# A change to a kernel

A Trainium2 kernel in raw Bass. Each change is traced through the code before it is run; then its result is given, and at the end why.

## The inputs

From the reference program:

~~~python
kernel_name = 'mk_prb_d1_jaxref_r4_8a2246'
~~~

The reference program's inputs, by name, type and shape:

~~~text
L0_attn_x: float32 [8, 1024, 256]
L0_attn_Wq: float32 [256, 256]
L0_attn_bq: float32 [256]
L0_attn_Wk: float32 [256, 256]
L0_attn_bk: float32 [256]
L0_attn_Wv: float32 [256, 256]
L0_attn_bv: float32 [256]
L0_attn_Wo: float32 [256, 256]
L0_attn_bo: float32 [256]
L0_attn_head_gates: float32 [16]
L0_attn_rel_bias: float32 [255, 16]
L0_ffn_k0: bool [512, 1024]
L0_ffn_k1: bool [1024, 1024]
L0_ffn_k2: bool [1024, 256]
L0_ffn_s0: float32 []
L0_ffn_s1: float32 []
L0_ffn_s2: float32 []
~~~

## The kernel

This version passes the check below. Parts that the changes do not touch are left out, as marked.

~~~python
from contextlib import ExitStack
import concourse.bass as bass
from concourse import mybir
F32 = mybir.dt.float32
BF16 = mybir.dt.bfloat16
U8 = mybir.dt.uint8
ALU = mybir.AluOpType
ACT = mybir.ActivationFunctionType
P = 128
H, D = 16, 16
TOPK = 32
MAXPOS = 128
# ... lines 13 to 15 left out
HQ = 4
PD = 32
# ... lines 18 to 21 left out
    def hold(eng, sem, value):
        eng.wait_ge(sem, value)
        if not isinstance(value, int):
            eng.sem_inc(tick, 1)
    return hold
def attention_ffn_kernel(nc, x, Wq, bq, Wk, bk, Wv, bv, Wo, bo, gates, rel, k0, k1, k2, s0, s1, s2, out):
    B, T, C = x.shape
    F0, F1 = k0.shape[1], k1.shape[1]
    KB = T // P
    NCH = B * 2
    CH = T // 2
    CT = CH // P
    CK = C // P
    QUADS = H // HQ
    TILES = KB * HQ
    BW = BAND * P
    FV = T // 2 + 2 * P
    assert CK == 2 and H * D == C and F0 == 1024 and F1 == 1024
    fvec = nc.dram_tensor("fvec", [H, FV], F32).ap()
# ... lines 41 to 47 stand in the diff
    nc.disable_value_cache = True
    with ExitStack() as whole:
        def tensors(ctx):
# ... lines 51 to 53 left out
        sb, _, _ = tensors(whole)
        ident = sb("ident", [P, P])
        flip = sb("flip", [P, P], BF16)
        woT = sb("woT", [P, QUADS, C])
        w0 = sb("w0", [P, CK, F0], BF16)
        w1 = sb("w1", [P, F0 // P, F1], BF16)
        w2 = sb("w2", [P, F1 // P, C], BF16)
        scales = sb("scales", [P, 3])
        with ExitStack() as early:
            sbe, _, _ = tensors(early)
            wT = sbe("wT", [P, 3, CK, C])
# ... lines 65 to 73 left out
def setup(nc, makers, g):
    sb, psum, sem = makers
    x, Wq, bq, Wk, bk, Wv, bv, Wo, bo = (g[n] for n in ("x", "Wq", "bq", "Wk", "bk", "Wv", "bv", "Wo", "bo"))
    gates, rel, k0, k1, k2, s0, s1, s2 = (g[n] for n in ("gates", "rel", "k0", "k1", "k2", "s0", "s1", "s2"))
    ident, flip, woT, wT, w0, w1, w2 = (g[n] for n in ("ident", "flip", "woT", "wT", "w0", "w1", "w2"))
    bqk, bvB, boB, scales = (g[n] for n in ("bqk", "bvB", "boB", "scales"))
    fvec, toep, far_q, block_of_key = (g[n] for n in ("fvec", "toep", "far_q", "block_of_key"))
    C, T, KB, CK, QUADS, BW, FV = (g[n] for n in ("C", "T", "KB", "CK", "QUADS", "BW", "FV"))
# ... lines 82 to 101 left out
    ps_o = psum("ps_o", [P, QUADS, C])
# ... lines 103 to 117 left out
    with nc.Block() as block:
        @block.sync
        def _(sp):
# ... lines 121 to 148 left out
            sp.dma_start(block_of_key, onehot[:, :, :].rearrange("r b c -> r (b c)")).then_inc(far_out, 16)
            for s in range(3):
                sp.wait_ge(far_done, s + 1)
                sp.dma_start(far_q[s], f_wide[:, :, :, :].rearrange("r h i c -> r h (i c)")).then_inc(far_out, 16)
            sp.wait_ge(far_out, 64)
            sp.wait_ge(band_out, 16 * (H // 4))
# ... lines 155 to 225 left out
        def _(pe):
            pe.wait_ge(loaded, LOADS)
            pe.wait_ge(ident_done, 1)
            for w in range(3):
                for kk in range(CK):
                    for o in range(CK):
                        last = pe.transpose(ps_w[:, w, kk, o * P:(o + 1) * P],
                                            w_nat[:, w, o, kk * P:(kk + 1) * P], ident[:, :])
            last.then_inc(turned, 1)
            pe.wait_ge(wo_ready, CK)
            for q in range(QUADS):
                for o in range(CK):
                    last = pe.transpose(ps_o[:, q, o * P:(o + 1) * P],
                                        wo_pad[:, o, q * HQ:(q + 1) * HQ, :].rearrange("p h d -> p (h d)"),
                                        ident[:, :])
            last.then_inc(turned, 1)
        @block.scalar
        def _(act):
            act.wait_ge(turned, 1)
            for w in range(3):
                act.activation(wT[:, w, :, :], ps_w[:, w, :, :], ACT.Copy)
            act.wait_ge(turned, 2)
            for q in range(QUADS):
                act.activation(woT[:, q, :], ps_o[:, q, :], ACT.Copy)
# ... lines 250 to 256 stand in the diff
    xt = sb("xt", [P, CT, C])
    xbo = sb("xbo", [P, CT, C])
    xn = sb("xn", [P, CT, C])
    stats = sb("stats", [P, CT, 6])
    mv = sb("mv", [P, CT, 2])
    var = sb("var", [P, CT])
    std = sb("std", [P, CT])
    rstd = sb("rstd", [P, CT])
    newt = sb("newt", [P, CT])
    xnT = sb("xnT", [P, CK, CH])
# ... lines 267 to 273 stand in the diff
    x_in = sem("x_in")
    x_used = sem("x_used")
    var_ready = sem("var_ready")
# ... lines 277 to 280 left out
    xbo_ready = sem("xbo_ready")
# ... lines 282 to 291 left out
    hold = holder(sem("tick"))
    DVE_STEPS = CT + CT + 5 + 1
    def chunks(eng, body):
        body(0, True, False)
        with eng.Fori(1, NCH - 1) as c:
            body(c, False, False)
        body(NCH - 1, False, True)
    with nc.Block() as block:
        @block.sync
        def _(sp):
            def load_x(c):
# ... lines 303 to 309 stand in the diff
                    sp.wait_ge(x_used, 2 * (c + 1))
                    load_x(c + 1)
                for n in range(NP):
                    sp.wait_ge(parts_ready, c * NP + n + 1)
                    if n < CK:
                        dst = x_parts[c // 2].rearrange("p k s (h t) -> h k p s t", h=2)[c % 2, n]
                    else:
                        dst = (q_parts if n < 2 * CK else k_parts)[c // 2].rearrange(
# ... lines 318 to 324 stand in the diff
            for n in range(2):
                sp.wait_ge(parts_out[n], 16 * NCH * NP // 2)
            sp.wait_ge(v_out, 16 * NCH)
# ... lines 328 to 340 stand in the diff
                    if n < CK:
                        hold(pool, xnT_ready, CK * c + n + 1)
                        src = xnT[:, n, :]
# ... lines 344 to 349 left out
                    for s in range(3):
                        pool.tensor_copy(dst[:, s, :], src).then_inc(parts_ready if s == 2 else pool_step, 1)
                        if s < 2:
                            pool.wait_ge(pool_step, 2 * s + 1)
                            pool.tensor_tensor(left[:, s, :], src, dst[:, s, :], ALU.subtract)\
                                .then_inc(pool_step, 1)
                            src = left[:, s, :]
# ... lines 357 to 365 left out
        def _(dve):
            def norm(c):
# ... lines 368 to 377 left out
                dve.reciprocal(rstd[:, :], std[:, :]).then_inc(dve_step, 1)
                hold(dve, dve_step, base + 2 * CT + 1)
                dve.tensor_tensor(newt[:, :], rstd[:, :], rstd[:, :], ALU.mult).then_inc(dve_step, 1)
                hold(dve, dve_step, base + 2 * CT + 2)
                dve.tensor_tensor(newt[:, :], newt[:, :], var[:, :], ALU.mult).then_inc(dve_step, 1)
                hold(dve, dve_step, base + 2 * CT + 3)
                dve.tensor_scalar(newt[:, :], newt[:, :], -0.5, 1.5, ALU.mult, ALU.add).then_inc(dve_step, 1)
                hold(dve, dve_step, base + 2 * CT + 4)
                dve.tensor_tensor(rstd[:, :], rstd[:, :], newt[:, :], ALU.mult).then_inc(dve_step, 1)
                hold(dve, dve_step, base + 2 * CT + 5)
                for t in range(CT):
                    last = dve.tensor_scalar(xn[:, t, :], xt[:, t, :], mv[:, t, 0:1], rstd[:, t:t + 1],
                                             ALU.subtract, ALU.mult)
                    if t == CT - 1:
                        last.then_inc(xn_ready, 1)
                hold(dve, xn_ready, c + 1)
                dve.sem_inc(x_used, 1)
                dve.sem_inc(dve_step, 1)
            def body(c, first, last):
                if not first:
# ... lines 398 to 404 stand in the diff
                if not last:
# ... lines 406 to 412 stand in the diff
            def root(c):
                act.wait_ge(var_ready, c + 1)
                act.activation(std[:, :], var[:, :], ACT.Sqrt).then_inc(std_ready, 1)
            def body(c, first, last):
# ... lines 417 to 419 left out
                for kk in range(CK):
                    act.activation(xnT[:, kk, :], ps_x[:, kk, :], ACT.Copy).then_inc(xnT_ready, 1)
                for u in range(QK):
# ... lines 423 to 426 left out
                    act.activation(piece[:, u % 2, :], ps_wide[:, u % 2, :], ACT.Identity,
                                   bias=bqk[:, w, m:m + 1], scale=D ** -0.5 if w == 0 else 1.0)\
# ... lines 429 to 434 left out
        def _(pe):
            def body(c, first, last):
# ... lines 437 to 445 left out
                def wide(u, k, lhs, rhs):
                    if not (first and u < 2):
                        pe.wait_ge(wide_taken, c * QK + u - 1)
                    for n in range(k):
                        mm = pe.matmul(ps_wide[:, u % 2, :], lhs(n), rhs(n), start=(n == 0), stop=(n == k - 1))
                    mm.then_inc(wide_ready, 1)
                def slim(u, k, lhs, rhs):
                    if not (first and u < 2):
                        pe.wait_ge(slim_taken, c * CT + u - 1)
                    for n in range(k):
                        mm = pe.matmul(ps_slim[:, u % 2, 0:C], lhs(n), rhs(n), start=(n == 0), stop=(n == k - 1))
                    mm.then_inc(slim_ready, 1)
# ... lines 458 to 460 left out
                for t in range(CT):
                    slim(t, CK, lambda n: xnT[:, n, t * P:(t + 1) * P], lambda n: wT[:, 2, n, :])
            chunks(pe, body)
def attend(nc, makers, g):
# ... lines 465 to 472 stand in the diff
    FT = T // QUADS
# ... lines 474 to 487 stand in the diff
    rest = sb("rest", [P, 8 + 3 * CHUNKS])
    eighth = sb("eighth", [P, CHUNKS])
    unseen = sb("unseen", [P, 2])
    hides = sb("hides", [P, 2])
    hidden_sb = sb("hidden_sb", [1, 4])
    ones = sb("ones", [P, 1])
    e_sb = sb("e_sb", [P, 4, T])
    pT = sb("pT", [P, 2, HQ, KB, P])
    top = sb("top", [P, 4, TOPK])
    neg_max = sb("neg_max", [P, 4])
    den = sb("den", [P, 2, HQ])
    rden = sb("rden", [P, 2, HQ])
    rwide = sb("rwide", [P, HQ, PD])
    orT = sb("orT", [P, 2, P])
    attnT = sb("attnT", [P, 2, P])
    y = sb("y", [P, 2, C])
    acc = sb("acc", [P, 2, KB, C])
    ps_s = psum("ps_s", [P, 2, T])
# ... lines 506 to 512 stand in the diff
    h1 = sb("h1", [P, MT, 3, FT], BF16)
    hf = sb("hf", [P, 2, 2, FT])
# ... lines 515 to 518 left out
    ffn_taken = sem("ffn_taken")
    split_step = sem("split_step")
# ... lines 521 to 526 stand in the diff
    s_ready = sem("s_ready")
    s_taken = sem("s_taken")
# ... lines 529 to 532 left out
    hidden_ready = sem("hidden_ready")
    hidden_in = sem("hidden_in")
    ones_ready = sem("ones_ready")
    max_ready = sem("max_ready")
    neg_ready = sem("neg_ready")
    e_ready = sem("e_ready")
    p_ready = sem("p_ready")
    p_turned = sem("p_turned")
    pT_ready = sem("pT_ready")
    rden_ready = sem("rden_ready")
    rwide_ready = sem("rwide_ready")
    pv_ready = sem("pv_ready")
    pv_taken = sem("pv_taken")
    attn_ready = sem("attn_ready")
    y_ready = sem("y_ready")
    y_taken = sem("y_taken")
# ... lines 549 to 567 stand in the diff
        with eng.Fori(1, NQ) as q:
            for i in range(TILES):
                body(q, i, False)
        if lag:
            for i in range(lag):
                body(NQ, i, False)
    with nc.Block() as block:
        @block.sync
        def _(sp):
            def load_qk(b, hq, slot):
                h = HQ * hq
                for r, (a, c) in enumerate(PAIRS):
                    for dst, src, s in ((q_sb, q_parts, a), (k_sb, k_parts, c)):
                        sp.dma_start(dst[D * r:D * (r + 1), slot, :, :],
                                     src[b, s, h * D:(h + HQ) * D, :].rearrange("(j d) t -> d j t", d=D))\
                          .then_inc(qk_in, 16)
                sp.dma_start(q_sb[QROWS:K_ROWS, slot, :, :],
                             far_q[:, :, h:h + HQ, :].rearrange("s r j t -> (s r) j t")).then_inc(qk_in, 16)
            def load_band(hq):
                sp.dma_start(band[:, :, :, :].rearrange("p j s c -> p j (s c)"),
                             toep[HQ * hq:HQ * (hq + 1)].rearrange("h p c -> p h c")).then_inc(band_in, 16)
# ... lines 589 to 596 stand in the diff
            def store_acc(n, b, slot):
                hold(sp, acc_y, KB * (n + 1))
                hold(sp, acc_f, n + 1)
                sp.dma_start(out[b].rearrange("(t p) e -> p t e", p=P), acc[:, slot, :, :]).then_inc(out_sent, 16)
                hold(sp, out_sent, 16 * (n + 1))
            load_band(0)
            for s in range(3):
                sp.dma_start(k_sb[QROWS + KB * s:QROWS + KB * (s + 1), :, :, :].rearrange("r a j t -> r (a j) t"),
                             block_of_key.unsqueeze(1).broadcast_to([KB, 2 * HQ, T])).then_inc(once_in, 16)
            load_qk(0, 0, 0)
            load_xp(0, 0)
            load_v(0, 0)
            load_acc(0, 0)
            def quad(hq, b, new_heads, last_of_heads):
                n = hq * B + b
                first, last = hq == 0 and new_heads, hq == QUADS - 1 and last_of_heads
                nb, nh, slot = (0, hq + 1, B % 2) if last_of_heads else (b + 1, hq, (b + 1) % 2)
                if not first:
                    hold(sp, s_ready, n * TILES)
                    if new_heads:
                        load_band(hq)
                if not last:
                    hold(sp, qk_in, QK_IN * (n + 1))
# ... lines 620 to 628 stand in the diff
                    load_acc(nb, slot)
            for hq in range(QUADS):
                quad(hq, 0, True, False)
                with sp.Fori(1, B - 1) as b:
                    quad(hq, b, False, False)
                quad(hq, B - 1, False, True)
            store_acc(NQ - 1, B - 1, (NQ - 1) % 2)
        @block.tensor
        def _(pe):
            def scores(q, i):
                qi, j, slot = i // HQ, i % HQ, q % 2
                t = q * TILES + i
                ps = ps_s[:, i % 2, :]
                near = range(max(qi - 3, 0), min(qi + 2, KB))
                for half in range(2):
                    blocks = [k for k in near if k // 4 == half]
                    mm = pe.matmul(ps[:, half * 512:(half + 1) * 512],
# ... lines 646 to 648 left out
                    for s in range(3 if blocks else 0):
                        c = (blocks[0] - qi + 3) * P
                        w = len(blocks) * P
# ... lines 652 to 681 stand in the diff
                for half in range(2):
                    if not (isinstance(t, int) and t == 0):
                        pe.wait_ge(pT_ready, 2 * t - 1 + half)
                    for k in range(4 * half, 4 * half + 4):
                        tr = pe.transpose(ps_t[:, half, (k % 4) * P:(k % 4 + 1) * P],
                                          e_sb[:, i % 4, k * P:(k + 1) * P], ident[:, :])
                    tr.then_inc(p_turned, 1)
            def body(q, i, first):
                t = q * TILES + i
                over = isinstance(q, int) and q == NQ
                if not over:
                    if i == 0:
                        if first:
# ... lines 695 to 705 stand in the diff
                if not (first and i < 3) and not (over and i >= 3):
# ... lines 707 to 752 stand in the diff
                    if unit == HU:
                        act.wait_ge(h_ready, q * HU + HU)
                    elif unit >= 2:
                        act.wait_ge(h_ready, q * HU + unit - 1)
                    elif not first:
                        act.wait_ge(*((h_ready, q * HU - 1), (acc_f, q))[unit])
                    layer = 2 if unit == HU else unit // (MT // 2)
                    ins = act.activation(hf[:, hf_slot(unit), :, :], ps_f[:, :, :],
                                         ACT.Identity if layer == 2 else ACT.Relu,
                                         scale=scales[:, layer:layer + 1])
                    if unit < HU:
                        u = unit % (MT // 2)
# ... lines 765 to 781 stand in the diff
                        act.wait_ge(pv_ready, q * KB + (i - 12) // HQ + 1)
                    for half in range(2):
# ... lines 784 to 807 stand in the diff
            def body(q, i, first):
                t = q * TILES + i
                over = isinstance(q, int) and q == NQ
                if not over:
                    hold(pool, max_ready, t + 1)
                    if not (first and i < 4):
# ... lines 814 to 844 stand in the diff
                    hold(pool, ffn_taken, q * UNITS + unit + 1)
                    src = hf[:, hf_slot(unit), :, :]
                    if unit < HU:
                        u = unit % (MT // 2)
                        parts = [(h0, h1)[unit // (MT // 2)][:, 2 * u:2 * u + 2, s, :] for s in range(3)]
                        pool.tensor_tensor(parts[1], src, parts[0], ALU.subtract)
                        pool.tensor_tensor(src, src, parts[0], ALU.subtract).then_inc(split_step, 1)
                        pool.wait_ge(split_step, 1)
# ... lines 853 to 862 stand in the diff
            def part_of(s, c):
                n = (T // 4 - c + CHUNKS - 1) // CHUNKS
# ... lines 865 to 867 left out
            def exact(i):
                s, tp, w = s_sb[:, i % 4, :], top[:, i % 4, :], work[:, :]
# ... lines 870 to 877 left out
            def body(q, i, first):
                t = q * TILES + i
# ... lines 880 to 886 stand in the diff
                        if c is not None:
                            ins = dve.max(ranks(i, 1, 8)[:, :, c], part_of(s_sb[:, i % 4, :], c))
                            if c == 3 and picks:
# ... lines 890 to 897 stand in the diff
                    deep = cand[:, (i - 1) % 4, 0:8]
                    dve.wait_ge(cand_ready, 1)
# ... lines 900 to 904 left out
                    if over:
# ... lines 906 to 920 left out
                if masks:
                    hold(dve, hidden_in, t - 1)
                    hidden = dve.value_load(hidden_sb[0:1, (i - 2) % 4:(i - 2) % 4 + 1].bitcast(mybir.dt.int32))
                    with dve.If(hidden != 0):
                        exact(i - 2)
                    hold(dve, e_ready, t - 1)
                    e, s = e_sb[:, (i - 2) % 4, :], s_sb[:, (i - 2) % 4, :]
                    mp, j = ((i - 2) // HQ) % 2, (i - 2) % HQ
                    dve.scalar_tensor_tensor(out=e, in0=s, scalar=top[:, (i - 2) % 4, TOPK - 1:TOPK], in1=e,
                                             op0=ALU.is_ge, op1=ALU.mult, accum_out=den[:, mp, j:j + 1])\
                       .then_inc(p_ready, 1)
                if picks:
                    dve.wait_ge(top_step, CHAIN + 2)
# ... lines 934 to 946 stand in the diff
def kernel(**inputs):
    import numpy as _np
# ... lines 949 to 953 left out
    for name in _INS:
# ... lines 955 to 957 left out
        args.append(nc.dram_tensor(f"in_{name}_dram", a.shape, _mybir.dt.from_np(a.dtype), kind="ExternalInput").ap())
    out = nc.dram_tensor("out_0_dram", inputs["L0_attn_x"].shape, F32, kind="ExternalOutput").ap()
# ... lines 960 to 962 left out
~~~

## The check

Each version is built for the chip and then run in the instruction-level simulator with its race detector on. The run must end, and the outputs must be finite and agree with the reference within bounds. A version can fail by a data race, a semaphore race, a deadlock, NaN or inf, wrong values, a read of memory that it has not written, or a refusal by the build. The simulator fills memory that was never written with NaN and refuses most reads of bytes that still belong to an earlier tile. The race detector takes semaphore waits and drains, with what follows from them, as order. Queue order serves between TensorE's matmuls and transposes, except in the row-tile case below; on another engine it does not order a compute instruction's write after an earlier compute instruction's read, whatever the distance. It also counts as data races, when nothing orders them, two engines on one PSUM bank and 32-partition quadrant, reads included; two matmuls from different row tiles of one tiling mode into one bank and quadrant; and two Pool instructions in which different Q7 cores both read or both write the same 16 partitions, the cores being counted from each operand's start partition. A wait on an engine's compute instruction covers its earlier compute instructions. Most reads of SBUF or PSUM bytes last written under another tensor's name are refused, padding included.

## Change 1, to the kernel above

~~~diff
--- before.py
+++ after.py
@@ -41,7 +41,7 @@
     toep = nc.dram_tensor("toep", [H, P, 3 * BW], BF16).ap()
     q_parts = nc.dram_tensor("q_parts", [B, 3, C, T], BF16).ap()
     k_parts = nc.dram_tensor("k_parts", [B, 3, C, T], BF16).ap()
-    v_pad = nc.dram_tensor("v_pad", [B, P, H, KB, PD], F32).ap()
+    v_all = nc.dram_tensor("v_all", [B, P, H, KB, D], F32).ap()
     far_q = nc.dram_tensor("far_q", [3, KB, H, T], BF16).ap()
     block_of_key = nc.dram_tensor("block_of_key", [KB, T], BF16).ap()
     x_parts = nc.dram_tensor("x_parts", [B, P, CK, 3, T], BF16).ap()
@@ -250,7 +250,7 @@
 def project(nc, makers, g):
     sb, psum, sem = makers
     x, out, ident, wT, bqk, bvB, boB = (g[n] for n in ("x", "out", "ident", "wT", "bqk", "bvB", "boB"))
-    x_parts, q_parts, k_parts, v_pad = (g[n] for n in ("x_parts", "q_parts", "k_parts", "v_pad"))
+    x_parts, q_parts, k_parts, v_all = (g[n] for n in ("x_parts", "q_parts", "k_parts", "v_all"))
     C, CK, CT, CH, NCH = (g[n] for n in ("C", "CK", "CT", "CH", "NCH"))
     QK = 2 * CK
     NP = CK + QK
@@ -267,7 +267,7 @@
     piece = sb("piece", [P, 2, CH])
     part = sb("part", [P, 2, 3, CH], BF16)
     left = sb("left", [P, 2, CH])
-    vt = sb("vt", [P, H, CT, PD])
+    vt = sb("vt", [P, H, CT, D])
     ps_x = psum("ps_x", [P, CK, CH])
     ps_wide = psum("ps_wide", [P, 2, CH])
     ps_slim = psum("ps_slim", [P, 2, 512])
@@ -303,7 +303,7 @@
                 sp.dma_start(xt[:, :, :], x[c // 2].rearrange("(h t p) e -> h p t e", p=P, h=2)[c % 2])\
                   .then_inc(x_in, 16)
             def body(c, first, last):
-                sp.wait_ge(xbo_ready, c + 2)
+                sp.wait_ge(xbo_ready, c + 1)
                 sp.dma_start(out[c // 2].rearrange("(h t p) e -> h p t e", p=P, h=2)[c % 2], xbo[:, :, :])\
                   .then_inc(res_out, 16)
                 if not last:
@@ -318,7 +318,7 @@
                             "s (m p) (h t) -> h m p s t", p=P, h=2)[c % 2, n % CK]
                     sp.dma_start(dst, part[:, n % 2, :, :]).then_inc(parts_out[n % 2], 16)
                 sp.wait_ge(slim_taken, (c + 1) * CT)
-                sp.dma_start(v_pad[c // 2].rearrange("p h (f k) d -> f p h (k d)", f=2)[c % 2],
+                sp.dma_start(v_all[c // 2].rearrange("p h (f k) d -> f p h (k d)", f=2)[c % 2],
                              vt[:, :, :, :].rearrange("p h k d -> p h (k d)")).then_inc(v_out, 16)
             load_x(0)
             chunks(sp, body)
@@ -328,13 +328,12 @@
             sp.wait_ge(res_out, 16 * NCH)
         @block.gpsimd
         def _(pool):
-            pool.memset(vt[:, :, :, :], 0.0).then_inc(xbo_ready, 1)
             def add_bias(c):
                 hold(pool, x_in, 16 * (c + 1))
                 pool.tensor_tensor(xbo[:, :, :], xt[:, :, :],
                                    boB[:, :].unsqueeze(1).broadcast_to([P, CT, C]), ALU.add)\
                     .then_inc(xbo_ready, 1)
-                hold(pool, xbo_ready, c + 2)
+                hold(pool, xbo_ready, c + 1)
                 pool.sem_inc(x_used, 1)
             def body(c, first, last):
                 for n in range(NP):
@@ -398,7 +397,7 @@
                     hold(dve, v_out, 16 * c)
                 for t in range(CT):
                     hold(dve, slim_ready, c * CT + t + 1)
-                    dve.tensor_tensor(vt[:, :, t, 0:D],
+                    dve.tensor_tensor(vt[:, :, t, :],
                                       ps_slim[:, t % 2, 0:C].rearrange("p (h d) -> p h d", d=D),
                                       bvB[:, :].rearrange("p (h d) -> p h d", d=D), ALU.add)\
                        .then_inc(slim_taken, 1)
@@ -406,7 +405,6 @@
                     hold(dve, x_turned, c + 1)
                     norm(c + 1)
             norm(0)
-            hold(dve, xbo_ready, 1)
             chunks(dve, body)
         @block.scalar
         def _(act):
@@ -465,8 +463,8 @@
     sb, psum, sem = makers
     ident, flip, woT, out = (g[n] for n in ("ident", "flip", "woT", "out"))
     w0, w1, w2, scales = (g[n] for n in ("w0", "w1", "w2", "scales"))
-    toep, x_parts, q_parts, k_parts, v_pad, far_q, block_of_key = (
-        g[n] for n in ("toep", "x_parts", "q_parts", "k_parts", "v_pad", "far_q", "block_of_key"))
+    toep, x_parts, q_parts, k_parts, v_all, far_q, block_of_key = (
+        g[n] for n in ("toep", "x_parts", "q_parts", "k_parts", "v_all", "far_q", "block_of_key"))
     B, T, C, KB, QUADS, TILES, BW = (g[n] for n in ("B", "T", "C", "KB", "QUADS", "TILES", "BW"))
     NQ = B * QUADS
     NT = NQ * TILES
@@ -474,14 +472,20 @@
     MT = w1.shape[1]
     UNITS = MT // 2 * 2 + 1
     HU = UNITS - 1
-    MMS = 12
+    PARTS = 3 * 2
+    plan = [(u, 0, PARTS * C // P) for u in range(MT // 2)]
+    for n, u in enumerate(range(MT // 2, UNITS)):
+        left = (TILES - len(plan)) // (UNITS - u) if n >= 3 else -(-(TILES - len(plan)) // (UNITS - u))
+        cuts = [PARTS * MT * c // left for c in range(left + 1)]
+        plan += [(u, a, b) for a, b in zip(cuts, cuts[1:])]
+    assert len(plan) == TILES and plan[-1][0] == HU
     K_ROWS = QROWS + 3 * KB
-    PV_LAG, OUT_LAG = 9, 11
-    PE_PV, PE_OUT = 10, 12
+    RDEN, RWIDE, PV, PV_COPY, OUT, OUT_COPY, OUT_ADD = 6, 9, 9, 11, 14, 13, 14
     q_sb = sb("q_sb", [P, 2, HQ, T], BF16)
     k_sb = sb("k_sb", [P, 2, HQ, T], BF16)
     band = sb("band", [P, HQ, 3, BW], BF16)
-    v_sb = sb("v_sb", [P, HQ, KB, PD])
+    v_next = sb("v_next", [P, HQ, KB, D])
+    v_sb = sb("v_sb", [P, HQ, KB, D])
     s_sb = sb("s_sb", [P, 4, T])
     work = sb("work", [P, T])
     cand = sb("cand", [P, 4, 8 * (CHUNKS + 1)])
@@ -506,7 +510,6 @@
     ps_t = psum("ps_t", [P, 2, 512])
     ps_o = psum("ps_o2", [P, 512])
     ps_f = psum("ps_f", [P, 2, FT])
-    flag = ps_o[0:1, 0:1]
     yc = 2 * P
     xp = sb("xp", [P, C // P, 3, FT], BF16)
     h0 = sb("h0", [P, MT, 3, FT], BF16)
@@ -521,6 +524,8 @@
     h_ready = sem("h_ready")
     acc_f = sem("acc_f")
     v_in = sem("v_in")
+    v_ready = sem("v_ready")
+    o_cleared = sem("o_cleared")
     once_in = sem("once_in")
     acc_in = sem("acc_in")
     out_sent = sem("out_sent")
@@ -549,19 +554,14 @@
     acc_y = sem("acc_y")
     hold = holder(sem("tick2"))
     QK_IN = 16 * (2 * len(PAIRS) + 1)
-    def ffn_slot(i):
-        if i % HQ == PE_PV % HQ:
-            return None
-        f = i // HQ * (HQ - 1) + (i % HQ if i % HQ < PE_PV % HQ else i % HQ - 1)
-        if f < MT // 2:
-            return f, 0, True
-        f -= MT // 2
-        return MT // 2 + f // 4, f % 4, f % 4 == 3
+    def in_group(q, i, lag):
+        return q * KB + (i - lag) // HQ if (i - lag) % HQ == 0 else None
     def ended_unit(i):
-        work = ffn_slot(i)
-        return work[0] if work and work[2] else None
+        return plan[i][0] if i + 1 == TILES or plan[i + 1][0] != plan[i][0] else None
     def hf_slot(unit):
         return 1 if unit == HU else unit % 2
+    def flag(i):
+        return ps_s[0:1, i % 2, 0:1]
     def quads(eng, body, lag):
         for i in range(TILES):
             body(0, i, True)
@@ -589,8 +589,8 @@
             def load_xp(b, hq):
                 sp.dma_start(xp[:, :, :, :], x_parts[b, :, :, :, FT * hq:FT * (hq + 1)]).then_inc(xp_in, 16)
             def load_v(b, hq):
-                sp.dma_start(v_sb[:, :, :, :].rearrange("p j k d -> p (j k d)"),
-                             v_pad[b, :, HQ * hq:HQ * (hq + 1)].rearrange("p j k d -> p (j k d)"))\
+                sp.dma_start(v_next[:, :, :, :].rearrange("p j k d -> p (j k d)"),
+                             v_all[b, :, HQ * hq:HQ * (hq + 1)].rearrange("p j k d -> p (j k d)"))\
                   .then_inc(v_in, 16)
             def load_acc(b, slot):
                 sp.dma_start(acc[:, slot, :, :], out[b].rearrange("(t p) e -> p t e", p=P)).then_inc(acc_in, 16)
@@ -620,9 +620,10 @@
                     load_qk(nb, nh, slot)
                     hold(sp, ffn_ready, n * UNITS + MT // 2)
                     load_xp(nb, nh)
+                if not last:
+                    hold(sp, v_ready, n + 1)
+                    load_v(nb, nh)
                 if not first:
-                    hold(sp, pv_ready, n * KB)
-                    load_v(b, hq)
                     store_acc(n - 1, B - 1 if new_heads else b - 1, (b + 1) % 2)
                 if not last:
                     hold(sp, acc_in, 16 * (n + 1))
@@ -652,30 +653,25 @@
                         mm = pe.matmul(ps[:, blocks[0] * P:blocks[0] * P + w], flip[:, :],
                                        band[:, j, s, c:c + w], start=False, stop=(s == 2))
                 mm.then_inc(s_ready, 1)
-            def feed_forward(q, first, unit, quarter, last):
-                if quarter == 0 and not (first and unit == 0):
+            def feed_forward(q, first, unit, a, b, last):
+                if a == 0 and not (first and unit == 0):
                     pe.wait_ge(ffn_taken, q * UNITS + unit)
                 if unit == 0:
                     pe.wait_ge(xp_in, 16 * (q + 1))
-                ks = range(C // P) if unit < MT // 2 else (2 * quarter, 2 * quarter + 1)
-                if unit == MT // 2:
-                    pe.wait_ge(h_ready, q * HU + quarter + 1)
-                if unit == HU:
-                    pe.wait_ge(h_ready, q * HU + MT // 2 + quarter + 1)
-                for k in ks:
-                    for s in range(3):
-                        for u in range(2):
-                            if unit < MT // 2:
-                                m = 2 * unit + u
-                                lhs, rhs = w0[:, k, m * P:(m + 1) * P], xp[:, k, s, :]
-                            elif unit < HU:
-                                m = 2 * (unit - MT // 2) + u
-                                lhs, rhs = w1[:, k, m * P:(m + 1) * P], h0[:, k, s, :]
-                            else:
-                                lhs, rhs = h1[:, k, s, u * P:(u + 1) * P], w2[:, k, :]
-                            mm = pe.matmul(ps_f[:, u, :], lhs, rhs,
-                                           start=(quarter == 0 and k == 0 and s == 0 and u == 0),
-                                           stop=(last and k == ks[-1] and s == 2), skip_group_check=True)
+                for n in range(a, b):
+                    k, s, u = n // PARTS, n % PARTS // 2, n % 2
+                    if n % (2 * PARTS) == 0 and unit in (MT // 2, HU):
+                        pe.wait_ge(h_ready, q * HU + (0 if unit < HU else MT // 2) + n // (2 * PARTS) + 1)
+                    if unit < MT // 2:
+                        m = 2 * unit + u
+                        lhs, rhs = w0[:, k, m * P:(m + 1) * P], xp[:, k, s, :]
+                    elif unit < HU:
+                        m = 2 * (unit - MT // 2) + u
+                        lhs, rhs = w1[:, k, m * P:(m + 1) * P], h0[:, k, s, :]
+                    else:
+                        lhs, rhs = h1[:, k, s, u * P:(u + 1) * P], w2[:, k, :]
+                    mm = pe.matmul(ps_f[:, u, :], lhs, rhs, start=(n == 0), stop=(last and n >= b - 2),
+                                   skip_group_check=True)
                 if last:
                     mm.then_inc(ffn_ready, 1)
             def turn(t, i):
@@ -695,11 +691,11 @@
                             pe.wait_ge(once_in, 48)
                         pe.wait_ge(qk_in, QK_IN * (q + 1))
                         pe.wait_ge(band_in, 16 * (q // B + 1))
-                    if not (first and i < 2):
-                        pe.wait_ge(s_taken, t - 1)
+                    if not (first and i < 4):
+                        pe.wait_ge(hidden_in, t - 3)
+                    elif i >= 2:
+                        pe.wait_ge(s_taken, i - 1)
                     scores(q, i)
-                    if ffn_slot(i):
-                        feed_forward(q, first, *ffn_slot(i))
                 if not (first and i < 5) and not (over and i >= 5):
                     pe.wait_ge(p_ready, t - 4)
                     turn(t - 5, i - 5)
@@ -707,46 +703,63 @@
                     if first and i == 3:
                         pe.wait_ge(ones_ready, 1)
                     pe.wait_ge(hides_ready, t - 2)
-                    if not (first and i < 4):
-                        pe.wait_ge(hidden_in, t - 3)
-                    if (i - 1) % HQ == PE_OUT % HQ and not (first and i <= PE_OUT):
-                        pe.wait_ge(y_taken, q * KB + (i - 1 - PE_OUT) // HQ + 1)
-                    if (i - 1) % HQ == PE_PV % HQ and not (first and i <= PE_PV):
-                        pe.wait_ge(pv_taken, q * KB + (i - 1 - PE_PV) // HQ + 1)
-                    pe.matmul(flag, hides[:, (i - 3) % 2:(i - 3) % 2 + 1], ones[:, :],
+                    if not over or i == 0:
+                        pe.wait_ge(s_taken, t)
+                    elif i == 2:
+                        pe.wait_ge(hidden_in, t - 4)
+                    pe.matmul(flag(i - 3), hides[:, (i - 3) % 2:(i - 3) % 2 + 1], ones[:, :],
                               start=True, stop=True).then_inc(hidden_ready, 1)
-                if i % HQ == PE_PV % HQ and not (first and i < PE_PV) and not (over and i >= PE_PV):
-                    m = q * KB + (i - PE_PV) // HQ
-                    mp = ((i - PE_PV) // HQ) % 2
-                    if i == PE_PV:
-                        pe.wait_ge(v_in, 16 * (q + 1))
-                    pe.wait_ge(pT_ready, 2 * HQ * (m + 1))
-                    if not (over and i >= 3):
-                        pe.wait_ge(hidden_in, t - 2)
-                    else:
+                if not (first and i < PV) and not (over and i >= PV):
+                    step = (i - PV) % HQ
+                    m = in_group(q, i, PV + step)
+                    mp = (i - PV) // HQ % 2
+                    if step == 0:
+                        if first and i == PV:
+                            pe.wait_ge(o_cleared, 1)
+                        else:
+                            pe.wait_ge(pv_taken, m)
+                        if i == PV:
+                            pe.wait_ge(v_ready, q + 1)
+                        pe.wait_ge(pT_ready, 2 * HQ * (m + 1))
+                    if step == (OUT - PV) % HQ + 1 and not (first and i < PV + HQ):
                         pe.wait_ge(y_taken, m)
-                    for k in range(KB):
+                    for k in range(KB // HQ * step, KB // HQ * (step + 1)):
                         for j in range(HQ):
-                            mm = pe.matmul(ps_o[PD * j:PD * (j + 1), 0:P], v_sb[:, j, k, :], pT[:, mp, j, k, :],
-                                           start=(k == 0), stop=(k == KB - 1))
-                    pe.wait_ge(rwide_ready, m + 1)
-                    mm = pe.transpose(ps_o[:, P:2 * P], rwide[:, :, :].rearrange("p j d -> p (j d)"), ident[:, :])
-                    mm.then_inc(pv_ready, 1)
-                if i % HQ == PE_OUT % HQ and not (first and i < PE_OUT) and not (over and i >= PE_OUT):
-                    m = q * KB + (i - PE_OUT) // HQ
-                    mp = ((i - PE_OUT) // HQ) % 2
-                    hq = q // B if i >= PE_OUT else (q - 1) // B
+                            mm = pe.matmul(ps_o[PD * j:PD * j + D, 0:P], v_sb[:, j, k, :], pT[:, mp, j, k, :],
+                                           start=(k == 0), stop=(k == KB - 1), skip_group_check=True)
+                    if step == HQ - 1:
+                        pe.wait_ge(rwide_ready, m + 1)
+                        mm = pe.transpose(ps_o[:, P:2 * P], rwide[:, :, :].rearrange("p j d -> p (j d)"),
+                                          ident[:, :])
+                        mm.then_inc(pv_ready, 1)
+                m = in_group(q, i, OUT)
+                if m is not None and not (first and i < OUT):
+                    hq = q // B if i >= OUT else (q - 1) // B
                     pe.wait_ge(attn_ready, m + 1)
-                    if not (over and i >= 3):
-                        pe.wait_ge(hidden_in, t - 2)
-                    pe.matmul(ps_o[:, yc:yc + C], attnT[:, mp, :], woT[:, hq, :], start=True, stop=True)\
-                      .then_inc(y_ready, 1)
-            quads(pe, body, PE_OUT)
+                    alone = over and i + HQ >= OUT
+                    if alone:
+                        pe.wait_ge(y_taken, m)
+                    pe.matmul(ps_o[:, yc:yc + C], attnT[:, (i - OUT) // HQ % 2, :], woT[:, hq, :],
+                              start=alone, stop=True, skip_group_check=True).then_inc(y_ready, 1)
+                if not over:
+                    feed_forward(q, first, *plan[i], ended_unit(i) is not None)
+            quads(pe, body, OUT - HQ + 1)
         @block.scalar
         def _(act):
             def body(q, i, first):
                 t = q * TILES + i
                 over = isinstance(q, int) and q == NQ
+                if not over:
+                    act.wait_ge(s_ready, t + 1)
+                    if not (first and i < 4):
+                        act.wait_ge(p_ready, t - 3)
+                    act.activation(s_sb[:, i % 4, :], ps_s[:, i % 2, :], ACT.Copy).then_inc(s_taken, 1)
+                if not (first and i < 2) and not (over and i >= 2):
+                    act.wait_ge(neg_ready, t - 1)
+                    if not (first and i < 6):
+                        act.wait_ge(p_turned, 2 * (t - 5))
+                    act.activation(e_sb[:, (i - 2) % 4, :], s_sb[:, (i - 2) % 4, :], ACT.Exp,
+                                   bias=neg_max[:, (i - 2) % 4:(i - 2) % 4 + 1]).then_inc(e_ready, 1)
                 unit = ended_unit(i)
                 if unit is not None and not over:
                     act.wait_ge(ffn_ready, q * UNITS + unit + 1)
@@ -765,17 +778,11 @@
                         ins = act.activation((h0, h1)[layer][:, 2 * u:2 * u + 2, 0, :], ps_f[:, :, :], ACT.Relu,
                                              scale=scales[:, layer:layer + 1])
                     ins.then_inc(ffn_taken, 1)
-                if not over:
-                    act.wait_ge(s_ready, t + 1)
-                    if not (first and i < 4):
-                        act.wait_ge(p_ready, t - 3)
-                    act.activation(s_sb[:, i % 4, :], ps_s[:, i % 2, :], ACT.Copy).then_inc(s_taken, 1)
-                if not (first and i < 2) and not (over and i >= 2):
-                    act.wait_ge(neg_ready, t - 1)
-                    if not (first and i < 6):
-                        act.wait_ge(p_turned, 2 * (t - 5))
-                    act.activation(e_sb[:, (i - 2) % 4, :], s_sb[:, (i - 2) % 4, :], ACT.Exp,
-                                   bias=neg_max[:, (i - 2) % 4:(i - 2) % 4 + 1]).then_inc(e_ready, 1)
+                if i == PV - 1 and not over:
+                    act.wait_ge(v_in, 16 * (q + 1))
+                    if not first:
+                        act.wait_ge(pv_ready, q * KB)
+                    act.activation(v_sb[:, :, :, :], v_next[:, :, :, :], ACT.Copy).then_inc(v_ready, 1)
                 if not (first and i < 4) and not (over and i >= 4):
                     mp, j = ((i - 4) // HQ) % 2, i % HQ
                     if not (first and i < 12):
@@ -784,24 +791,24 @@
                         act.wait_ge(p_turned, 2 * (t - 4) + 1 + half)
                         act.activation(pT[:, mp, j, 4 * half:4 * half + 4, :], ps_t[:, half, :], ACT.Copy)\
                            .then_inc(pT_ready, 1)
-                if i % HQ == (PV_LAG + 1) % HQ and not (first and i < PV_LAG + 1) and not (over and i > PV_LAG):
-                    m = q * KB + (i - PV_LAG - 1) // HQ
+                if not (first and i < 2) and not (over and i >= 2):
+                    act.wait_ge(hidden_ready, t - 1)
+                    act.activation(hidden_sb[:, (i - 2) % 4:(i - 2) % 4 + 1], flag(i - 2), ACT.Copy)\
+                       .then_inc(hidden_in, 1)
+                m = in_group(q, i, PV_COPY)
+                if m is not None and not (first and i < PV_COPY):
                     act.wait_ge(pv_ready, m + 1)
-                    if not (first and i == PV_LAG + 1):
+                    if not (first and i == PV_COPY):
                         act.wait_ge(attn_ready, m)
                     act.activation(orT[:, :, :], ps_o[:, 0:2 * P], ACT.Copy).then_inc(pv_taken, 1)
-                if not (first and i < 2) and not (over and i >= 2):
-                    act.wait_ge(hidden_ready, t - 1)
-                    act.activation(hidden_sb[:, (i - 2) % 4:(i - 2) % 4 + 1], flag, ACT.Copy)\
-                       .then_inc(hidden_in, 1)
-                if i % HQ == OUT_LAG % HQ and not (first and i < OUT_LAG) and not (over and i >= OUT_LAG):
-                    m = q * KB + (i - OUT_LAG) // HQ
+                m = in_group(q, i, OUT_COPY)
+                if m is not None and not (first and i < OUT_COPY):
                     act.wait_ge(y_ready, m + 1)
-                    if not (first and i < OUT_LAG + 2 * HQ):
+                    if not (first and i < OUT_COPY + 2 * HQ):
                         act.wait_ge(acc_y, m - 1)
-                    act.activation(y[:, ((i - OUT_LAG) // HQ) % 2, :], ps_o[:, yc:yc + C], ACT.Copy)\
+                    act.activation(y[:, (i - OUT_COPY) // HQ % 2, :], ps_o[:, yc:yc + C], ACT.Copy)\
                        .then_inc(y_taken, 1)
-            quads(act, body, OUT_LAG)
+            quads(act, body, OUT_COPY - HQ + 1)
         @block.gpsimd
         def _(pool):
             pool.memset(ones[:, :], 1.0).then_inc(ones_ready, 1)
@@ -814,31 +821,30 @@
                         hold(pool, e_ready, t - 3)
                     pool.tensor_scalar(neg_max[:, i % 4:i % 4 + 1], top[:, i % 4, 0:1], -1.0, None, ALU.mult)\
                         .then_inc(neg_ready, 1)
-                if i % HQ == 0 and not (first and i < HQ):
-                    m = q * KB + i // HQ - 1
-                    if not (over and i > 0):
-                        hold(pool, rden_ready, m + 1)
-                        if not (first and i < 2 * HQ):
-                            hold(pool, pv_ready, m)
-                        pool.tensor_copy(rwide[:, :, :],
-                                         rden[:, (i // HQ - 1) % 2, :].unsqueeze(2).broadcast_to([P, HQ, PD]))\
-                            .then_inc(rwide_ready, 1)
-                if i % HQ == (PV_LAG + 1) % HQ and not (first and i < PV_LAG + 1) and not (over and i > PV_LAG):
-                    m = q * KB + (i - PV_LAG - 1) // HQ
-                    mp = ((i - PV_LAG - 1) // HQ) % 2
+                m = in_group(q, i, RWIDE)
+                if m is not None and not (first and i < RWIDE) and not (over and i >= RWIDE):
+                    hold(pool, rden_ready, m + 1)
+                    if not (first and i == RWIDE):
+                        hold(pool, pv_ready, m)
+                    pool.tensor_copy(rwide[:, :, :],
+                                     rden[:, (i - RWIDE) // HQ % 2, :].unsqueeze(2).broadcast_to([P, HQ, PD]))\
+                        .then_inc(rwide_ready, 1)
+                m = in_group(q, i, PV_COPY)
+                if m is not None and not (first and i < PV_COPY) and not (over and i >= PV_COPY):
                     hold(pool, pv_taken, m + 1)
-                    if not (first and i < PV_LAG + 1 + 2 * HQ):
+                    if not (first and i < PV_COPY + 2 * HQ):
                         hold(pool, y_ready, m - 1)
-                    pool.tensor_tensor(attnT[:, mp, :], orT[:, 0, :], orT[:, 1, :], ALU.mult).then_inc(attn_ready, 1)
-                if i % HQ == (OUT_LAG + 1) % HQ and not (first and i < OUT_LAG + 1) and not (over and i > OUT_LAG):
-                    m = q * KB + (i - OUT_LAG - 1) // HQ
-                    tile = (i - OUT_LAG - 1) // HQ
-                    if tile % KB == 0:
+                    pool.tensor_tensor(attnT[:, (i - PV_COPY) // HQ % 2, :], orT[:, 0, :], orT[:, 1, :], ALU.mult)\
+                        .then_inc(attn_ready, 1)
+                m = in_group(q, i, OUT_ADD)
+                if m is not None and not (first and i < OUT_ADD):
+                    tile = (i - OUT_ADD) // HQ
+                    if tile == 0:
                         hold(pool, acc_in, 16 * (q + 1))
-                    if i == 0:
+                    if i == OUT_ADD % HQ:
                         hold(pool, acc_f, q)
                     hold(pool, y_taken, m + 1)
-                    a = acc[:, (q if i > OUT_LAG else q + 1) % 2, tile % KB, :]
+                    a = acc[:, (q if tile >= 0 else q + 1) % 2, tile % KB, :]
                     pool.tensor_tensor(a, a, y[:, tile % 2, :], ALU.add).then_inc(acc_y, 1)
                 unit = ended_unit(i)
                 if unit is not None and not over:
@@ -853,10 +859,10 @@
                         pool.sem_inc(split_step, -1)
                         pool.tensor_tensor(parts[2], src, parts[1], ALU.subtract).then_inc(h_ready, 1)
                     else:
-                        hold(pool, acc_y, q * KB + (TILES - 1 - OUT_LAG - 1) // HQ + 1)
+                        hold(pool, acc_y, q * KB + (TILES - 1 - OUT_ADD) // HQ + 1)
                         a = acc[:, :, :, :].rearrange("p s (g u) e -> p s g u e", u=2)[:, q % 2, q // B, :, :]
                         pool.tensor_tensor(a, a, src, ALU.add).then_inc(acc_f, 1)
-            quads(pool, body, OUT_LAG + 1)
+            quads(pool, body, OUT_ADD - HQ + 1)
         @block.vector
         def _(dve):
             CHAIN = 2 * (TOPK // 8) - 1
@@ -880,7 +886,8 @@
                 over = isinstance(q, int) and q == NQ
                 chunks = iter([] if over else range(CHUNKS))
                 picks = not (first and i < 1) and not (over and i >= 1)
-                masks = not (first and i < 2)
+                masks = not (first and i < 2) and not (over and i >= 2)
+                m = in_group(q, i, RDEN)
                 def fill(n):
                     for _ in range(n):
                         c = next(chunks, None)
@@ -890,8 +897,15 @@
                                 ins.then_inc(max_ready, 1)
                             if c == CHUNKS - 1:
                                 ins.then_inc(cand_ready, 1)
+                if m is not None and not (first and i < RDEN):
+                    dve.wait_ge(p_ready, t - 2)
                 if not over:
                     hold(dve, s_taken, t + 1)
+                if m is not None and not (first and i < RDEN):
+                    mp = (i - RDEN) // HQ % 2
+                    if not (first and i < RDEN + 2 * HQ):
+                        hold(dve, rwide_ready, m - 1)
+                    dve.reciprocal(rden[:, mp, :], den[:, mp, :]).then_inc(rden_ready, 1)
                 if picks:
                     tp = top[:, (i - 1) % 4, :]
                     src = cand[:, (i - 1) % 4, 0:8 + 3 * CHUNKS]
@@ -934,13 +948,8 @@
                     dve.sem_inc(top_step, -(CHAIN + 2))
                     dve.tensor_tensor(hides[:, (i - 1) % 2:(i - 1) % 2 + 1], unseen[:, (i - 1) % 2:(i - 1) % 2 + 1],
                                       tp[:, TOPK - 1:TOPK], ALU.is_gt).then_inc(hides_ready, 1)
-                if masks and j == HQ - 1:
-                    m = q * KB + (i - 2) // HQ
-                    hold(dve, p_ready, t - 1)
-                    if not (first and i < 3 * HQ):
-                        hold(dve, rwide_ready, m - 1)
-                    dve.reciprocal(rden[:, mp, :], den[:, mp, :]).then_inc(rden_ready, 1)
-            quads(dve, body, 2)
+            dve.memset(ps_o[:, 0:P], 0.0).then_inc(o_cleared, 1)
+            quads(dve, body, RDEN - HQ + 1)
 _INS = ["L0_attn_x", "L0_attn_Wq", "L0_attn_bq", "L0_attn_Wk", "L0_attn_bk", "L0_attn_Wv", "L0_attn_bv",
         "L0_attn_Wo", "L0_attn_bo", "L0_attn_head_gates", "L0_attn_rel_bias", "L0_ffn_k0", "L0_ffn_k1",
         "L0_ffn_k2", "L0_ffn_s0", "L0_ffn_s1", "L0_ffn_s2"]
~~~

### Trace

1. Hunks in order.
   - `v_pad` becomes `v_all` (last axis D=16); `vt` shrinks; its memset goes and `xbo_ready` targets drop by one.
   - `plan` replaces `ffn_slot`; the lags become RDEN 6, RWIDE 9, PV 9, PV_COPY 11, OUT 14, OUT_COPY 13, OUT_ADD 14.
   - `v_next`, `v_ready` and `o_cleared` are added.
   - `flag` moves from `ps_o` to `ps_s[0:1, i % 2, 0:1]`.
   - SP loads `v_next`.
   - PE: feed-forward by `n`, new waits, PV spread over four iterations with M=16, y with `start=alone`.
   - ACT is reordered and copies `v_next` to `v_sb`.
   - Pool uses `in_group`.
   - DVE moves the reciprocal, clears `ps_o[:, 0:P]`, and drains three bodies.

2. Projection. Without the memset, are all bytes of `vt` written? DVE writes `vt[:, :, t, :]` for every t, all D columns, and SP stores after `slim_taken >= (c+1)*CT`. `add_bias(c)` now makes `xbo_ready` c+1, and both printed waits use c+1. `hold(dve, xbo_ready, 1)` served only the memset. The store and `load_v` both use `v_all`, `load_v` with 4·8·16 elements per partition. SBUF: `v_next` 2 KiB plus `v_sb` 2 KiB equals the old 4 KiB `v_sb`. PSUM: `ps_s` 4 banks, `ps_t` 2, `ps_o` 1, `ps_f` 1, as before.

3. `plan`, with MT=8, TILES=32: units 0–3 take 12 products each at i=0..3. Units 4, 5, 6 take six tiles each in cuts of 8; units 7 and 8 take five each, with cuts 0, 9, 19, 28, 38, 48. The total is 4+18+10=32 and the assertion holds. Odd cuts merely split the u pair. `start=(n == 0)` clears the single `ps_f` bank, so u=1 then overwrites. Waits fall at n=0, 12, 24, 36: unit 4 asks `h_ready` 1..4, unit 8 asks 5..8, matching k=0, 2, 4, 6. Unit 7 ends at i=26 and unit 8 reaches n=36 at i=30.

4. Flag in `ps_s`. At PE iteration t, scores use slot t%2, and flag t-3 the other slot, last held by scores t-1. `pe.wait_ge(s_taken, t)` shows t-1 was copied. Scores t+1 then overwrite that slot after `hidden_in >= t-2`, which covers flag t-3. Does `hidden_in >= t-3` imply that scores t-2 were copied? ACT emits that increment in iteration t-2, after its `s_taken` of tile t-2. For i=2, 3 the `elif` asks `s_taken`. Drain: i=0 waits `s_taken` NT, emitted after flag NT-4 was copied, so i=1 is safe in slot 0; i=2 waits `hidden_in` NT-2, covering flag NT-3 in slot 1. Each slot has its own banks, so no collision with ACT arises.

5. `ps_o`, one bank: PV columns 0–127, transpose 128–255, y 256–511. Group m runs PV steps 0..3 at i=9+4m..12+4m; y of group m is at 14+4m, which is step 1 of group m+1. Would y with `start=False` add to the old y? The Trainium skill's PSUM page says that a first matmul clears the whole bank's bits on each 32-partition quadrant it touches. The four k=0 matmuls at step 0 cover all four quadrants, so y overwrites at step 1, and having no start it leaves the PV bits alone. In the drain, y at i=2 and 6 still accompany PV step 1; i=10 has no PV, and there `alone` gives start=True after `y_taken`.

6. Rows 16–31 of each quadrant, columns 0–127: who writes them before `orT` copies all 128? `dve.memset(ps_o[:, 0:P], 0.0)`, a legal fp32 PSUM write, and PE waits `o_cleared` at i=9. The PSUM page says inactive rows keep their data, so they stay zero. Transposed `rwide` fills all 128 rows, giving zero in `attnT` there.

7. Collisions in `ps_o`. PV step 0 waits `pv_taken >= m`, so the `orT` copy of m-1 is over. ACT copies y only after `y_ready`; PE's next touch is step 2, which waits `y_taken >= m`. At i=15: m=1, so y 0 has been copied. The skipped i=11 has no y before it. The pair closes.

8. V buffering. ACT at i=8 waits `v_in >= 16(q+1)` and `pv_ready >= q*KB`. The last PV of the previous q ends at PE i=8, step 3, before that iteration's feed-forward, so ACT can proceed and PE's i=9 waits `v_ready`. SP reloads `v_next` after `v_ready >= n+1`. That precedes `store_acc(n-1)`, whose last `acc_y` comes at Pool i=10 of n, so SP closes no circle.

9. Deadlock. ACT iteration t waits for: feed-forward of PE t, flag and turn of PE t+1, PV step 3 one iteration ahead (ACT 11, PE 12), y one ahead (ACT 13, PE 14). PE t+1 needs before its flag only `hidden_in` t-2 (ACT t-1), `s_taken` t+1 (early in ACT t), `p_ready` t-3, `hides_ready` t-1 (DVE t-1). PE 4m+14 needs `attn_ready` m+1: Pool 4m+11 after ACT 4m+11, which needs PE 4m+12. PE 4m+12 needs `rwide_ready`, Pool 4m+9, which needs PE 4m+8. At a new unit PE t+1 waits `ffn_taken` of ACT t, which waits only PE t and older Pool work. All arrows lead backward.

10. DVE: at i=4m+6, `wait_ge(p_ready, t - 2)` asks 4m+4, all four `den` columns. Can the later `den` write, at 4m+10, pass the reciprocal's read? The wait at 4m+10 asks `p_ready` 4m+8, signalled after that reciprocal, so it covers it. `rden` waits `rwide_ready >= m-1`. This wait is bare where DVE elsewhere uses `hold`; a `hold` follows at once, and in the drain the value is an integer. The Trainium skill does not say why `tick` exists.

11. Drains: PE runs i=0..10, last y at 10; ACT 0..9, last y copy at 9; Pool 0..10, last add at 10; DVE 0..2, last reciprocal at 2. Counts end at the final group. Pool's add at i=2 waits `acc_f >= q`; unit 8 waits `acc_y` q·8+5, matching adds at 14, 18, 22, 26, 30. `acc` slots and tiles 5..7 follow from negative `tile`. `y` and `attnT` parity agree between writer and reader.

12. Weighing: no fault was found. The riskiest new access is y accumulating into `ps_o` inside an open PV group, closed by the step 0 starts on all quadrants and by `y_taken` at step 2. The remaining doubt lies in the long wait web and the bare DVE wait. The forecast is a pass.

Verdict before the run: it passes the check (chance of passing: 80 in 100).

### Result

The version passed the check.

## Why change 1 passed

A near version deadlocked:

~~~text
DeadlockException: Deadlock detected!
simulate(): machine quiescent with 5 timeline(s) still parked — deadlock:
  The program has branches, so an instruction said to be still to come may never run.
  Core 0: PE is stuck at I-3156 (EventSemaphore, just before kernel.py:728): o_cleared (Sem144) is 0 and must be >= 1. Nothing found on this core adds to it.
  Core 0: PL is stuck at I-10628 (EventSemaphore, just before kernel.py:822): max_ready (Sem157) is 9 and must be >= 10. DVE I-12396 (Max, kernel.py:895) would add 1, but comes 21 instructions after I-12362, where DVE is stuck; 54 more instructions would add to it.
[cut]
~~~

From that version to this one:

~~~diff
--- before.py
+++ after.py
@@ -949,4 +949,5 @@
                     dve.tensor_tensor(hides[:, (i - 1) % 2:(i - 1) % 2 + 1], unseen[:, (i - 1) % 2:(i - 1) % 2 + 1],
                                       tp[:, TOPK - 1:TOPK], ALU.is_gt).then_inc(hides_ready, 1)
+            dve.memset(ps_o[:, 0:P], 0.0).then_inc(o_cleared, 1)
             quads(dve, body, RDEN - HQ + 1)
 _INS = ["L0_attn_x", "L0_attn_Wq", "L0_attn_bq", "L0_attn_Wk", "L0_attn_bk", "L0_attn_Wv", "L0_attn_bv",
~~~

The easiest place to break is the padding of `ps_o`. The change narrows each PV matmul to `ps_o[PD * j:PD * j + D, 0:P]`, 16 of every 32 rows, while ACT still copies all 128 rows with `ps_o[:, 0:2 * P]` into `orT`. `dve.memset(ps_o[:, 0:P], 0.0).then_inc(o_cleared, 1)` writes the other 16 rows. PE runs `pe.wait_ge(o_cleared, 1)` before its first PV matmul, so DVE and PE do not meet in the bank. The PSUM page says data in the inactive partitions of a written quadrant stays untouched, so the zeros last.

The near version differs by that memset alone. Its message puts PE at `o_cleared (Sem144) is 0 and must be >= 1` and finds nothing that adds to it; Pool's `max_ready` of 9 against 10 is likely a knock-on. The code's rule is that a wait needs an increment that can run. Dropping the wait as well was not run; the copy would then read rows that nothing wrote under the name `ps_o2`, which the check refuses or shows as NaN.

The shared bank also holds: step 0 of each PV group starts four matmuls that clear the bits in all four quadrants, so y with `start=alone` False overwrites at step 1, and `y_taken` gates step 2.

On a chip. No chip run of this version is shown, and a pass in the simulator leaves that open.

The trace in hindsight. The forecast was right. Step 6 decided it: it asked who writes rows 16–31 of each quadrant and named the memset and the wait on `o_cleared`; step 5 closed the shared bank.

Step 9 is false where it says PE t+1 needs before its flag "only" `hidden_in`, `s_taken`, `p_ready` and `hides_ready`. The turn of tile t-4 also waits `pT_ready` up to 2(t-4), met by ACT t-1, and i = 0 adds `qk_in` and `band_in`. The step is also too narrow where it says that ACT t "waits only PE t and older Pool work": before that activation ACT t waits `p_ready` t-3, which DVE raises. The backward order still stands.

The pass settles step 12's doubts for this simulated run: the wait web ends, and the bare DVE wait on `p_ready` draws no semaphore race. Step 2's count of `xbo_ready` rests on the calls of `add_bias`, which are in left-out lines.

To carry over. When a matmul's output is narrowed inside a buffer that is still copied whole, find the instruction that writes the remaining rows, and check that the semaphore waited on for it has an increment.
